# A change to a kernel

A Trainium2 kernel in raw Bass. Each change is traced through the code before it is run; then its result is given, and at the end why.

## The inputs

The reference program's inputs, by name, type and shape:

~~~text
x: float32 [4, 512, 512]
fside_BxS2xS2_0: float32 [4, 512, 512]
ctx_1024: float32 [4, 512, 256]
L0_attn_q_weight: float32 [512, 512]
L0_attn_k_weight: float32 [512, 512]
L0_attn_v_weight: float32 [512, 512]
L0_attn_o_weight: float32 [512, 512]
L0_attn_q_bias: float32 [512]
L0_attn_k_bias: float32 [512]
L0_attn_v_bias: float32 [512]
L0_attn_o_bias: float32 [512]
L0_ffn_router_w: float32 [8, 512]
L0_ffn_w1: float32 [2048, 512]
L0_ffn_b1: float32 [2048]
L0_ffn_w2: float32 [512, 2048]
L0_ffn_b2: float32 [512]
~~~

## The kernel

This version passes the check below. Parts that the changes do not touch are left out, as marked.

~~~python
from contextlib import ExitStack
import concourse.bass as bass
from concourse import mybir
F32, BF16, F16, U32 = mybir.dt.float32, mybir.dt.bfloat16, mybir.dt.float16, mybir.dt.uint32
ALU, ACT, AX = mybir.AluOpType, mybir.ActivationFunctionType, mybir.AxisListType
RMAX = bass.bass_isa.ReduceOp.max
P = 128
B, S, D = 4, 512, 512
T = B * S
NT = T // P
CT = D // P
HEADS, DH = 32, 16
CHUNK = 64
NC = T // CHUNK
GH = 4
NG = HEADS // GH
NI = B * NG
KB = S // P
# ... lines 19 to 32 left out
RING = 4
MROW = 48
Q_PARTS = (0, 0, 1)
K_PARTS = (0, 1, 0)
LOW = 64
ROW_UNIT = 2.0 ** 12
QK_TOP = 2.0 ** 12
QK_BOUND = 1400.0 * QMAX
class Own:
    def __init__(self, eng, sem):
        self.eng, self.sem, self.n = eng, sem, 0
    def __call__(self, ins):
        self.n += 1
        ins.then_inc(self.sem, 1)
        self.eng.wait_ge(self.sem, self.n)
def decoder_kernel(nc, x, fside, ctxw, wq, wk, wv, wo, wt, brows, router, w1, b1, w2, b2, out):
    ctx = ExitStack()
    with ctx:
        def sb(name, shape, dt=F32):
            return ctx.enter_context(nc.sbuf_tensor(name, shape, dt))
        def sem(name):
            return ctx.enter_context(nc.semaphore(name))
        def dram(name, shape, dt=F32):
            return nc.dram_tensor(name, shape, dt, kind="Internal").ap()
        slab = [sb(f"slab{i}", [P, 8192]) for i in range(5)]
        WB = sb("WB", [P, 4, CT, D], BF16)
        X = slab[0][:, :].rearrange("p (t d) -> p t d", d=D)
# ... lines 60 to 66 stand in the diff
        WI = slab[4][:, 4096:6144].bitcast(BF16).rearrange("p (r o d) -> p r o d", r=2, o=CT)
        WTMP = slab[4][:, 6144:8192].rearrange("p (o d) -> p o d", o=CT)
        V = slab[4][:, :].rearrange("p (b g k c) -> p b g k c", b=B, g=NG, k=KB)
        DGI = slab[2][:, 5120:7168].rearrange("p (m d) -> p m d", d=D)
        DGS = slab[2][:, 4096:5120].rearrange("p (m d) -> p m d", d=D)
        SWI = slab[3][:, 6144:7680].rearrange("p (m d) -> p m d", d=D)
        CBP = slab[3][:, 0:768].bitcast(BF16).rearrange("p (m d) -> p m d", d=D)
        DGO, SWIO = slab[4][:, 4352:4864], slab[4][:, 4864:5376]
        CBPO = slab[4][:, 4096:4352].bitcast(BF16)
        QP = slab[2][:, 4096:6144].bitcast(F16).rearrange("p (r h q) -> p r h q", r=RING, h=2)
        KP = slab[2][:, 6144:8192].bitcast(F16).rearrange("p (r h q) -> p r h q", r=RING, h=2)
        PROB = slab[3][:, :].rearrange("p (k h q) -> p k h q", k=KB, h=GH)
        CTX = slab[1][:, :].rearrange("p (g q) -> p g q", q=S)
        H2 = slab[1][:, :].rearrange("p (t d) -> p t d", d=D)
        DIN = (D, FFH)
        def tiles(n, lo, width, dt=F32):
            a = slab[n][:, lo:lo + (width * 4 if dt == F32 else width * 2)]
            a = a if dt == F32 else a.bitcast(dt)
            return a.rearrange("p (t d) -> p t d", t=4)
        def turned(n, lo, w):
            return slab[n][:, lo:lo + w * 2].bitcast(BF16).rearrange("p (i t) -> p i t", i=w // P)
        LSTEPS = 2 * B
        wbf = WB[:, :, :, :].rearrange("p a b c -> p (a b c)").bitcast(F32)
        def chain(n):
            return n % 2
# ... lines 92 to 126 left out
        EARLY = NI - RING
        ROWS_A = (B - 1) * NG * GH
# ... lines 129 to 131 left out
        identf, ones = sb("identf", [P, P]), sb("ones", [P, P])
# ... lines 133 to 135 left out
        VST = HB[:, 2:4].rearrange("p r (k h c) -> p r k h c", k=KB, h=GH)
        stats = sb("stats", [P, NT, 6])
        mv = sb("mv", [P, NT, 2])
        ve, rstd, half = sb("ve", [P, NT]), sb("rstd", [P, NT]), sb("half", [P, NT])
        sw, swi, wamax = sb("sw", [P, 4, CT]), sb("swi", [P, 4, CT]), sb("wamax", [P, CT])
        brow = sb("brow", [4, D])
        hot = sb("hot", [P, S], BF16)
# ... lines 143 to 146 left out
        s0col = sb("s0col", [P, NT])
# ... lines 148 to 150 left out
        NM = SWV[:, 144:144 + 16 * RING].rearrange("p (r n) -> p r n", r=RING)
# ... lines 152 to 200 left out
        LGT = route(S)
# ... lines 202 to 213 left out
        PS = ctx.enter_context(nc.psum_tensor("PS", [P, 8, 512], F32))
        WTRB = PS[:, 4:6, :].rearrange("p a b -> p (a b)").bitcast(BF16).rearrange("p (i o) -> p i o", i=CT)
        QKS = [dram(f"{n}_split", [3, NI, 2 * DH, 2, S], F16) for n in "qk"]
# ... lines 217 to 219 left out
        DEN = dram("denominators", [NI * GH, S])
        BCN = B * CT * (S // CHUNK)
        def bc(ap):
            return ap.unsqueeze(2).broadcast_to([P, ap.shape[1], CHUNK])
# ... lines 224 to 230 left out
        PASSES = ("bias", "scale", "round", "back")
# ... lines 232 to 239 left out
        dve_own, pool_own = sem("dve_own"), sem("pool_own")
# ... lines 241 to 250 left out
        qk_mm, qk_scaled, qk_h, qk_l = (sem(n) for n in ("qk_mm", "qk_scaled", "qk_h", "qk_l"))
        bound_ready, bounds_ready, scale_ready, kp_ready, identh_ready = (
            sem(n) for n in ("bound_ready", "bounds_ready", "scale_ready", "kp_ready", "identh_ready"))
        split_out = [sem(f"split_out{r}") for r in range(3)]
        v_mm, v_scaled = sem("v_mm"), sem("v_scaled")
        qk_in = [sem(f"qk_in{r}") for r in range(RING)]
# ... lines 257 to 267 left out
        l_xabs, l_wabs, l_h2, l_max, l_maxt, l_ratio, l_root, l_roots, l_row, l_xs, l_scale, l_xscaled, l_scaled, l_xq, l_wq, l_qt, l_rowt, l_out = (
            sem("l_" + n) for n in ("xabs", "wabs", "h2", "max", "maxt", "ratio", "root", "roots", "row", "xs", "scale", "xscaled", "scaled", "xq", "wq", "qt",
# ... lines 270 to 283 left out
        def steps(eng, body):
            for i in range(RING):
                body(i, i)
            with eng.Fori(1, NI // RING - 1) as n:
                for r in range(RING):
                    body(n * RING + r, r)
            for i in range(NI - RING, NI):
                body(i, i % RING)
        ORDER = [(0, 0), (1, 0), (0, 1), (1, 1), (2, 0), (2, 1), (3, 0), (3, 1)]
        DONE = {k: ORDER.index((k, 1)) for k in range(KB)}
# ... lines 294 to 307 left out
        def qk_banks(u):
            return 2 * (u % 2)
# ... lines 310 to 313 left out
        def early_pairs(u):
            first = sum(PAIRS_AT[:u])
            return list(enumerate(EARLY_PAIRS))[first:first + PAIRS_AT[u]]
        def exists(j):
            return not isinstance(j, int) or 0 <= j < NI
# ... lines 319 to 323 left out
        def wait(eng, semaphore, value):
            if not isinstance(value, int) or value > 0:
# ... lines 326 to 328 left out
        def _(sp):
            weights = (wq, wk, wv, wo)
            def load_w(m):
                sp.dma_start(WR[:, m % 2], weights[m].rearrange("(o p) d -> p o d", p=P)).then_inc(w_in[m], 16)
            def load_x(b):
                sp.dma_start(X[:, 4 * b:4 * b + 4], x[b].rearrange("(t p) d -> p t d", p=P)).then_inc(x_in[b], 16)
# ... lines 335 to 340 left out
            sp.dma_start(brow[:, :], brows).then_inc(b_in, 16)
            for m in (2, 3):
                sp.wait_ge(wi_ready, m - 1)
                load_w(m)
            for m in range(4):
                sp.dma_start(WT3[:, m] if m < 3 else WOT[:, :, :], wt[m].rearrange("(i p) o -> p i o", p=P)).then_inc(wt_in, 16)
            def load_qk(i, r):
                for a in range(2):
                    for m, dst in enumerate((QP, KP)):
                        src = QKS[m][:, bass.ds(i, 1), DH * a:DH * a + DH].rearrange("s i j h q -> j (s i) (h q)")
                        sp.dma_start(dst[LOW * a:LOW * a + MROW, r].rearrange("p h q -> p (h q)"),
                                     src).then_inc(qk_in[r], 16)
            def store_split(u):
                sp.wait_ge(qk_l, u + 1)
                half, m, o = u // 8, u % 2, u % 8 // 2
                for slot, part in enumerate((Q_PARTS, K_PARTS)[m]):
                    sp.dma_start(QKS[m][slot].rearrange("(b g) x h q -> (g x h) b q", b=B)[P * o:P * o + P, 2 * half:2 * half + 2],
                                 SPLIT[:, u % 3, part].rearrange("p (b q) -> p b q", b=2)).then_inc(split_out[u % 3], 16)
            def send_maxima(j, r):
                wait(sp, mt_copied, j + 1)
                for a in range(2):
                    sp.dma_start(QP[LOW * a + MROW:LOW * a + MROW + 2, r % RING].rearrange("c h (t q) -> c (h t) q", t=4),
                                 MT[16 * a:16 * a + 16, r % 2]).then_inc(mrow_in[r % 2], 16)
            for u in range(NT):
                store_split(u)
# ... lines 366 to 377 stand in the diff
            for r in range(3):
                sp.wait_ge(split_out[r], 48 * len(range(r, NT, 3)))
            def send_context(i, r):
                sp.wait_ge(cx_copied, i + 1)
                g = (i - r % 2) // 2 if isinstance(i, int) else (i - r % 2) * S
                for h in range(GH):
                    p0 = 64 * (r % 2) + DH * h
                    dst = CTX[p0:p0 + DH, g] if isinstance(i, int) else slab[1][p0:p0 + DH, bass.ds((i - r % 2) * (S // 2), S)]
                    sp.dma_start(dst, CXS[32 * h:32 * h + DH, r % 2]).then_inc(cx_out[r % 2], 16)
                sp.dma_start(DEN[bass.ds(i * GH, GH)], CXS[DH:P:32, r % 2]).then_inc(cx_out[r % 2], 16)
            def body(i, r):
                if exists(i + 3):
                    wait(sp, st_ready, 16 * i)
                    load_qk(i + 3, (r + 3) % RING)
                if exists(i + 1):
                    send_maxima(i + 1, r + 1)
                if not (isinstance(i, int) and i == 0):
                    send_context(i - 1, (r - 1) % RING)
                if isinstance(i, int) and i == EARLY:
                    sp.dma_start(DENS[0:ROWS_A], DEN[0:ROWS_A]).then_inc(den_in[0], 16)
            steps(sp, body)
            send_context(NI - 1, RING - 1)
            for c in cx_out:
                sp.wait_ge(c, 5 * 16 * (NI // 2))
            sp.dma_start(DENS[ROWS_A:P], DEN[ROWS_A:P]).then_inc(den_in[1], 16)
            sp.wait_ge(pv_done, KB * NI)
            for n in range(LSTEPS):
                if n >= 4:
                    sp.wait_ge(l_wq, n - 3)
                src = (fside, ctxw)[layer(n)][batch(n)]
                sp.dma_start(LW[chain(n)][layer(n)], src.rearrange("(o p) d -> p o d", p=P)).then_inc(lw_in[n % 4], 16)
            sp.wait_ge(l_wmax, LSTEPS)
            sp.dma_start(RWRAW[0:E], router).then_inc(rw_in, 16)
            sp.dma_start(b1col[:, :], b1.rearrange("(j p) -> p j", p=P), allow_slow_non_contiguous=True).then_inc(b12_in, 16)
            sp.dma_start(b2row, b2.unsqueeze(0).broadcast_to([P, D])).then_inc(b12_in, 16)
            sp.wait_ge(x2_done, 3)
            sp.dma_start(WRAW1, w1.rearrange("(c p) f -> p c f", p=P)).then_inc(w1_in, 16)
            for k, b in enumerate((0, 2, 1, 3)):
                sp.wait_ge(x2_done, k + 1)
                sp.dma_start(out[b].rearrange("(t p) d -> p t d", p=P), X[:, 4 * b:4 * b + 4]).then_inc(x2_out, 16)
            sp.wait_ge(logit_mm, B)
            sp.dma_start(WRAW2, w2.rearrange("(j p) o -> p j o", p=P)).then_inc(w2_in, 16)
            sp.wait_ge(y_out, 16 * ST)
        @block.gpsimd
        def _(pool):
# ... lines 423 to 426 left out
            own(nc.gpsimd.memset(half[:, :], -0.5))
            nc.gpsimd.memset(ones[:, :], 1.0).then_inc(consts, 1)
            own(nc.gpsimd.memset(rnd[:, 0:1], ROUND))
            nc.gpsimd.memset(rnd[:, 1:2], -ROUND).then_inc(consts, 1)
            def diagonal(dst, scale, signal):
                nc.gpsimd.tensor_tensor(dst.rearrange("p (o q) -> p o q", q=P),
                                        identf[:, :].unsqueeze(1).broadcast_to([P, CT, P]),
                                        scale.unsqueeze(2).broadcast_to([P, CT, P]), ALU.mult).then_inc(signal, 1)
# ... lines 435 to 442 left out
            def inv_std(lo, hi, k):
                pool.wait_ge(ve_ready, k)
                r, v, h = (by_chain(a[:, :])[:, :, lo:hi] for a in (rstd, ve, half))
# ... lines 446 to 458 left out
            for u in range(NT):
                pool.wait_ge(qk_h, u + 1)
                nc.gpsimd.tensor_tensor(SPLIT[:, u % 3, 1], XF[u % 3], SPLIT[:, u % 3, 0], ALU.subtract).then_inc(qk_l, 1)
            pool.wait_ge(v_scaled, NT)
            own(nc.gpsimd.memset(VST[:, :, :, :, DH:32], 1.0))
            def body(i, r):
                wait(pool, pv_done, KB * (i - 1))
                src = slab[4][:, bass.ds(i * (KB * 64), KB * 64)].rearrange("p (k h j) -> p k h j", k=KB, h=GH)
                for k in range(KB):
                    ins = nc.gpsimd.tensor_copy(VST[:, r % 2, k, :, 0:DH], src[:, k])
                ins.then_inc(vst_ready, 1)
                if isinstance(i, int) and i in (EARLY, EARLY + 1):
                    n = 64 * (i - EARLY)
                    nc.gpsimd.tensor_copy(SPREAD.rearrange("p (r j) -> p r j", j=DH)[:, n:n + 64],
                                          identf[:, n:n + 64].unsqueeze(2).broadcast_to([P, 64, DH])).then_inc(consts, 1)
# ... lines 474 to 489 left out
            def inv_std_of(b, k):
                pool.wait_ge(ve_ready, k)
                t = slice(KB * b, KB * b + KB)
                nc.gpsimd.tensor_tensor(rstd[:, t], ve[:, t], half[:, t], ALU.pow).then_inc(rstd_ready, 1)
# ... lines 494 to 512 left out
            for h in range(2):
                own(nc.gpsimd.tensor_copy(later[:, h].rearrange("p (t e) -> p t e", e=E),
                                          same.unsqueeze(1).broadcast_to([P, 2 * NT, E])))
# ... lines 516 to 521 left out
            def root_of_norm(k):
                pool.wait_ge(f_sum, k + 1)
                nc.gpsimd.tensor_tensor(froot[:, k:k + 1], froot[:, k:k + 1], half[:, 0:1], ALU.pow).then_inc(f_top, 1)
# ... lines 525 to 538 left out
        def _(dve):
# ... lines 540 to 551 left out
            def moments(lo, hi):
                for t in range(NT):
                    if lo <= t // KB % 2 < hi:
# ... lines 555 to 558 left out
            def moments_of(b):
                for t in range(KB * b, KB * b + KB):
                    ins = nc.vector.bn_aggr(mv[:, t], stats[:, t])
                own(ins)
                nc.vector.tensor_scalar(ve[:, KB * b:KB * b + KB], mv[:, KB * b:KB * b + KB, 1], LN_EPS, None,
# ... lines 564 to 589 left out
            def chunk_bias_parts(k, ps, scale, part, first=0):
                y = CBY[:, first:first + part.shape[1]]
                dve.wait_ge(cb_ready, k)
                own(nc.vector.tensor_tensor(y, ps, scale, ALU.mult))
# ... lines 594 to 599 left out
            def projection_scales():
                for m in range(2):
                    ins = nc.vector.tensor_tensor(AQ[:, m], s0[:, :].unsqueeze(1).broadcast_to([P, CT, NC]),
                                                  sw[:, m].unsqueeze(2).broadcast_to([P, CT, NC]), ALU.mult)
# ... lines 604 to 607 left out
            def scaled(u):
                half, m, o = u // 8, u % 2, u % 8 // 2
                dve.wait_ge(qk_mm, u + 1)
                if u >= 3:
                    dve.wait_ge(qk_l, u - 2)
                ps = PS[:, qk_banks(u):qk_banks(u) + 2].rearrange("p a (n k) -> p (a n) k", k=CHUNK)
                nc.vector.tensor_tensor(by_chunk(XF[u % 3]), ps, bc(AQ[:, m, o, 16 * half:16 * half + 16]),
                                        ALU.mult).then_inc(qk_scaled, 1)
            def quantise(k, bias_parts):
                s = small
                flat = {n: s[n][:, :] for n in s}
                def each_tile(ap):
                    return ap[:, :].rearrange("p (b n) -> p b n", b=B).unsqueeze(2).broadcast_to([P, B, CT, NC // B])
# ... lines 621 to 643 left out
                own(nc.vector.tensor_tensor(flat["mn"].rearrange("p (c b n) -> p c b n", b=B, c=CT), over_channels(s["cbias"]),
                                            s0i[:, :].rearrange("p (b n) -> p b n", b=B).unsqueeze(1).broadcast_to(
                                                [P, CT, B, NC // B]), ALU.mult))
                nc.vector.tensor_copy(CBX[k - 1].rearrange("p c (b g n) -> p (c b) g n", b=B, g=4),
                                      flat["mn"].rearrange("p (c n) -> p c n", n=NC // B).unsqueeze(2).broadcast_to(
                                          [P, CT * B, 4, NC // B]))
                for n, m in enumerate(((0, 1, 2), (3,))[k - 1]):
                    ins = nc.vector.tensor_scalar(PICKS[k - 1][n].rearrange("p (b g n) -> p b g n", b=B, g=4),
                                                  s0i[0:4, :].rearrange("p (b n) -> p b n", b=B).unsqueeze(2).broadcast_to(
                                                      [4, B, 4, NC // B]), identf[0:4, m:m + 1], None, ALU.mult)
                ins.then_inc(cbt_ready, 1)
                own(nc.vector.tensor_scalar(tm[:, :].bitcast(U32), tmaxb[:, :].bitcast(U32), 23, None, ALU.logical_shift_right))
                own(nc.vector.tensor_scalar(top_bits[:, :], tmaxb[:, :].bitcast(U32), MANTISSA, None, ALU.bitwise_and))
                own(nc.vector.tensor_tensor(four(s["inv"]), four(s["pw"]).bitcast(U32), each_tile(tm).bitcast(U32), ALU.subtract))
                own(nc.vector.tensor_tensor(four(s["sc"]), four(s["mx"]).bitcast(U32), each_tile(top_bits), ALU.is_gt))
                own(nc.vector.tensor_tensor(flat["sc"], flat["sc"], flat["inv"], ALU.add))
                own(nc.vector.tensor_scalar(flat["sc"], flat["sc"], -7.0, EXPONENT, ALU.max, ALU.mult))
                own(nc.vector.tensor_scalar(bits("inv"), flat["sc"], 127.0 * EXPONENT, None, ALU.add))
                own(nc.vector.tensor_scalar(tm[:, :], tmaxb[:, :], 1.0 / QMAX, None, ALU.mult))
                own(nc.vector.tensor_tensor(four(s["sc"]), four(s["inv"]), each_tile(tm), ALU.mult))
                own(nc.vector.tensor_scalar(flat["sc"], flat["sc"], 1e-9, None, ALU.max))
                own(nc.vector.reciprocal(flat["inv"], flat["sc"]))
                nc.vector.tensor_tensor(four(s["pws"]), four(s["sc"]), each_tile(s0i), ALU.mult).then_inc(qs_ready, 1)
                dve.wait_ge(qs_ready, k)
                def one_pass(kind, lo, hi):
                    part, v = quantised(lo, hi)
                    if kind == "bias":
                        own(nc.vector.tensor_tensor(v, v, bc(s["cbias"][:, lo:hi]), ALU.subtract))
                    if kind == "scale":
                        own(nc.vector.tensor_tensor(v, v, bc(s["inv"][:, lo:hi]), ALU.mult))
                    if kind == "round":
                        own(nc.vector.tensor_scalar(part, part, ROUND, ROUND, ALU.add, ALU.subtract))
                    if kind == "back":
                        nc.vector.tensor_tensor(by_chunk(QTF[:, CHUNK * lo:CHUNK * hi]), v, bc(s["pws"][:, lo:hi]),
                                                ALU.mult).then_inc(q_dve, 1)
                for kind in PASSES:
                    one_pass(kind, 0, Q_HALF)
                bias_parts()
                for u in range(2):
                    ins = nc.vector.tensor_copy(s0col[64 * u:64 * u + 64, :],
                                                s0[64 * u:64 * u + 64, :].rearrange("p (t u) -> p u t", u=2)[:, u])
                    own(ins)
                if k == 1:
                    projection_scales()
                for u, kind in enumerate(PASSES):
                    if k == 1:
                        scaled(u)
                    one_pass(kind, Q_HALF, Q_DVE)
            own(nc.vector.tensor_copy(COMB.rearrange("p (t j) -> p t j", j=8), identb[0:8, 0:8].unsqueeze(1).broadcast_to([8, 16, 8])))
            own(nc.vector.tensor_copy(GROUP.rearrange("p (b g j) -> p b g j", b=4, g=4),
                                      identf[0:4, 0:4].unsqueeze(1).unsqueeze(3).broadcast_to([4, 4, 4, 8])))
            dve.wait_ge(hot_mm, 2)
            nc.vector.tensor_copy(hot[:, :], PS[:, 7, :]).then_inc(hot_ready, 1)
            nc.vector.tensor_copy(below[:, :], PS[:, 6, 0:2]).then_inc(hot_ready, 1)
            for b in range(B):
                dve.wait_ge(x_in[b], 16)
                statistics(KB * b, KB * b + KB)
                if b < 2:
                    weight(b)
            bound_of_scores()
            moments(0, 2)
            weight(2)
            dve.wait_ge(rstd_ready, 1)
            normal_rows(1, range(NT))
            weight(3)
            for b in range(B):
                dve.wait_ge(rows_out, KB * (b + 1))
                extremes(b)
            def bias_parts():
                dve.wait_ge(swi_out, 1)
                chunk_bias_parts(1, PS[:, 4:6], SWI[:, 0:2], CBP[:, 0:2])
                chunk_bias_parts(1, PS[:, 7:8], SWI[:, 2:3], CBP[:, 2:3], 2)
            quantise(1, bias_parts)
            nc.vector.tensor_copy(identh, identf[:, :]).then_inc(identh_ready, 1)
            def maxima_of_pair(j, x, ring, bank):
# ... lines 719 to 721 left out
                if x == 7:
# ... lines 723 to 725 left out
                    nc.vector.tensor_scalar(MS_PARTS[:, 0], nm, 1.0 / ROW_UNIT, None, ALU.mult).then_inc(ms_ready, 1)
                    dve.wait_ge(ms_ready, 2 * j + 1)
                    nc.vector.scalar_tensor_tensor(MS_PARTS[:, 1], nm, 1.0 / ROW_UNIT, MS_PARTS[:, 0], ALU.mult,
# ... lines 729 to 733 left out
            for u in range(NT):
                if u >= len(PASSES):
                    scaled(u)
                early = early_pairs(u)
                for _, (j, x) in early[:1]:
# ... lines 739 to 741 left out
                for _, (j, x) in early[1:]:
                    maxima_of_pair(j, x, j, EARLY_BANK)
            def maxima(i, r):
                for j, ahead, x, n in pairs(i):
                    maxima_of_pair(j, x, (r + ahead) % RING, SBANKS[x % 2])
                    if n == TURN_STEP and exists(i + 1):
                        turned_maxima(i + 1, (r + 1) % RING, STBANK[TURN % 3])
                if isinstance(i, int) and i == NI - 2:
                    turned_maxima(i + 1, (r + 1) % RING, STBANK[TURN % 3])
# ... lines 751 to 764 left out
            def bias_parts():
                dve.wait_ge(swi_out, 3)
                chunk_bias_parts(2, PS[:, 7:8], SWIO.unsqueeze(1), CBPO.unsqueeze(1))
            quantise(2, bias_parts)
# ... lines 769 to 771 left out
            for t in range(NT):
# ... lines 773 to 775 left out
                nc.vector.scalar_tensor_tensor(HB[:, t % 4], PS[:, t % 4], s0col[:, t:t + 1], SWO[:, :],
# ... lines 777 to 782 left out
            for b in (0, 2):
                statistics(KB * b, KB * b + KB)
# ... lines 785 to 793 left out
            def weight_maxima(n):
                dve.wait_ge(l_wabs, n + 1)
                largest_of_tiles(LWM[chain(n)][:, 0:width(n)], absolute(ABSW, n), l_wmax)
# ... lines 797 to 818 left out
            def smooth(n):
                c, w = chain(n), width(n)
                for a, v in enumerate((xin(n), LW[c][layer(n)])):
                    dve.wait_ge(l_row, 2 * n + a + 1)
                    nc.vector.tensor_tensor(v, v, PS[:, 4 * c + 2 + a:4 * c + 3 + a, 0:w].broadcast_to([P, 4, w]),
# ... lines 824 to 841 left out
                    dve.wait_ge(l_silu, 2 * (n // 4) + c + 1)
                    own(nc.vector.tensor_tensor(LA[c], LH[c][:, :, 0:FFH], LH[c][:, :, FFH:D], ALU.mult))
                else:
                    b = batch(n)
                    dve.wait_ge(l_h, 4 * n + 4)
                    nc.vector.tensor_tensor(X[:, 4 * b:4 * b + 4], X[:, 4 * b:4 * b + 4], LH[c], ALU.add
                                            ).then_inc(x2_done, 1)
                    dve.wait_ge(x2_done, 2 * (n // 4) + c + 1)
                    if n < 6:
                        statistics(4 * b, 4 * b + 4)
            def prepare(n):
                scaled_maxima(n)
                if n + 1 < LSTEPS:
                    weight_maxima(n + 1)
                ratio(n)
                both_roots(n)
            def meanwhile(n):
                if n == 0:
                    statistics(3 * KB, 4 * KB)
                if n == 1:
                    moments(1, 2)
                if n in (2, 3):
                    second_norm(n + 2)
                if n in (4, 5):
# ... lines 866 to 873 stand in the diff
            for n in range(LSTEPS):
                smooth(n)
                if n:
                    product(n - 1)
                steps_of_rounding(n)
                if n and n - 1 not in (2, 3):
                    finish(n - 1)
                if n + 1 < LSTEPS:
                    prepare(n + 1)
                meanwhile(n)
            dve.wait_ge(rstd_ready, 4)
            normal_rows(2, NORM2[0:4])
            nc.vector.tensor_reduce(same, identf[:, :].rearrange("p (k e) -> p e k", e=E), AX.X, ALU.add).then_inc(same_ready, 1)
            own(nc.vector.memset(RWT, 0.0))
            dve.wait_ge(rwt_ready, 1)
            nc.vector.tensor_copy(RWT[:, :, 0:E], PS[:, 3, 0:CT * E].rearrange("p (c e) -> p c e", e=E)).then_inc(rwt_ready, 1)
            statistics(KB, 2 * KB)
            moments_of(1)
            normal_rows(2, NORM2[4:6], 4)
            product(LSTEPS - 1)
            finish(LSTEPS - 1)
            normal_rows(2, NORM2[6:8], 6)
            statistics(3 * KB, 4 * KB)
            moments_of(3)
# ... lines 898 to 918 left out
            nc.vector.tensor_tensor(LG, LG, mxl.unsqueeze(2).broadcast_to([P, NT, E]), ALU.subtract).then_inc(lg_ready, 1)
# ... lines 920 to 922 left out
            own(nc.vector.tensor_tensor(PR, PR, wgt.unsqueeze(2).broadcast_to([P, NT, E]), ALU.mult))
# ... lines 924 to 934 left out
            own(nc.vector.tensor_tensor(OH, iota8.unsqueeze(1).broadcast_to([P, 2 * NT, E]),
                                        idxf.rearrange("p k t -> p (k t)").unsqueeze(2).broadcast_to([P, 2 * NT, E]),
# ... lines 937 to 957 left out
            own(nc.vector.tensor_tensor(LG, iota8.unsqueeze(1).broadcast_to([P, NT, E]),
                                        tile.unsqueeze(2).broadcast_to([P, NT, E]), ALU.is_equal))
            nc.vector.tensor_tensor(TILE_META, LG.unsqueeze(3).broadcast_to([P, NT, E, RECORD]),
                                    META.unsqueeze(2).broadcast_to([P, NT, E, RECORD]), ALU.mult)
            for n in range(0, NT, 4):
                nc.vector.tensor_tensor(PLACE[:, n:n + 4], iotap.unsqueeze(1).broadcast_to([P, 4, P]),
                                        row[:, n:n + 4].unsqueeze(2).broadcast_to([P, 4, P]), ALU.is_equal
# ... lines 965 to 1025 left out
        def _(pe):
# ... lines 1027 to 1037 left out
            nc.tensor.matmul(PS[:, 7, :].rearrange("p (j c) -> p j c", c=CHUNK),
                             COMB,
                             identb[0:8, 0:8].unsqueeze(2).broadcast_to([8, 8, CHUNK]), start=True,
# ... lines 1041 to 1063 left out
            for m in range(3):
                pe.wait_ge(dgi_ready, m + 1)
                nc.tensor.matmul(PS[:, m, :], ones[:, :], DGI[:, m], start=True, stop=True).then_inc(swi_ready, 1)
            pe.wait_ge(dg_ready, 1)
            nc.tensor.matmul(PS[:, 4, :], ones[:, :], DGS[:, 0], start=True, stop=True).then_inc(swrow_ready, 1)
# ... lines 1069 to 1075 left out
                    ins = nc.tensor.matmul(PS[:, bank, :], PICKS[k - 1][n], brow[:, :], start=False, stop=True)
                ins.then_inc(cb_ready, 1)
            pe.wait_ge(swi_out, 1)
            pe.wait_ge(wt_in, 64)
            pe.wait_ge(b_in, 16)
            pe.wait_ge(swi_out, 2)
            chunk_bias(1, 0, (4, 5, 7))
            pe.wait_ge(hot_ready, 2)
            pe.wait_ge(q_dve, 1)
            def score_pair(j, x, ring, bank):
                if x == 0:
                    pe.wait_ge(qk_in[ring], j * (64 // RING) + (64 - 64 // RING * ring))
                p, t = x // 4, x % 4
                for a in range(2):
                    rows = slice(LOW * a, LOW * a + MROW)
                    ins = nc.tensor.matmul(PS[:, bank + a, :], QP[rows, ring, p, P * t:P * t + P], KP[rows, ring, p, :],
                                           start=True, stop=True)
                ins.then_inc(s_ready, 1)
            def turned_in(j, bank):
                pe.wait_ge(ms_ready, 2 * j + 2)
                nc.tensor.transpose(PS[0:32, bank, 0:64].bitcast(F16), MS, identh).then_inc(mt_ready, 1)
            def early_scores(n, j, x):
                wait(pe, s_free, n)
                score_pair(j, x, j, EARLY_BANK)
            def scores(i, r, lo, hi):
# ... lines 1101 to 1117 stand in the diff
                    pe.wait_ge(cbp_ready, 1)
                for q in range(2):
                    b = 2 * half + q
                    ins = nc.tensor.matmul(PS[:, qk_banks(u) + q, :], CBP[32 * b:32 * b + PARTS, m, P * o:P * o + P],
                                           hot[32 * b:32 * b + PARTS, :], start=False, stop=True)
                ins.then_inc(qk_mm, 1)
            def values(u):
                if u == TURN_AT + 1:
                    pe.wait_ge(mt_copied, 1)
                if u >= 2:
                    pe.wait_ge(v_scaled, u - 1)
                for i in range(CT):
                    nc.tensor.matmul(PS[:, 6 + u % 2, :], QT[:, u // 4, i, P * (u % 4):P * (u % 4) + P], WB[:, 2, i],
                                     start=i == 0, stop=False)
            def values_bias(u):
                r0, c0 = 32 * (u // KB), P * (u % KB)
                if u == 0:
# ... lines 1135 to 1153 stand in the diff
                    pe.wait_ge(v_scaled, u)
# ... lines 1155 to 1162 stand in the diff
            def turn_maxima_of(j, i):
                wait(pe, probs, 16 * i + TURN - 2)
                turned_in(j, STBANK[TURN % 3])
            def st_bank_free(i, t):
                n = st_turn(t) - 3
                if n < 0:
                    wait(pe, probs, 16 * (i - 1) + (14, 15, 13)[n + 3] + 1)
                elif n != TURN:
                    pe.wait_ge(probs, 16 * i + (n if n < TURN else n - 1) + 1)
                elif exists(i + 1):
                    pe.wait_ge(mt_copied, i + 2)
                else:
                    pe.wait_ge(probs, 16 * i + n - 2)
            def context(i, r, k, half):
                if half == 0:
                    pe.wait_ge(probs, 16 * i + 2 * DONE[k] + 2)
                    if k == 0:
                        pe.wait_ge(vst_ready, i + 1)
                        wait(pe, cx_copied, i)
                cols = slice(S // 2 * half, S // 2 * half + S // 2)
                for h in range(GH):
                    ins = nc.tensor.matmul(PS[32 * h:32 * h + 32, 6, cols], VST[:, r % 2, k, h, :], PROB[:, k, h, cols],
                                           start=k == half == 0, stop=k == KB - 1, skip_group_check=True)
                if half:
                    ins.then_inc(pv_done, 1)
            def body(i, r):
                if isinstance(i, int) and i == NI - 1:
                    pe.wait_ge(s_free, 8 * NI)
                for s, (k, p) in enumerate(ORDER):
# ... lines 1192 to 1194 left out
                    for a in range(2):
                        st_bank_free(i, 2 * s + a)
                        rows = slice(LOW * a, LOW * a + MROW + 2)
                        nc.tensor.matmul(PS[:, st_bank(2 * s + a), :], KP[rows, r, p, P * k:P * k + P], QP[rows, r, p, :],
                                         start=True, stop=True).then_inc(st_ready, 1)
                    if s < 4 and not (isinstance(i, int) and i == 0):
                        context(i - 1, (r - 1) % RING, 2 + s // 2, s % 2)
# ... lines 1202 to 1205 left out
                    if isinstance(i, int) and i == NI - 1 and s in SPREADS:
                        n = sum(SPREADS[q] for q in SPREADS if q < s)
                        spread(n, n + SPREADS[s])
            def spread(lo, hi):
                for n in range(lo, hi):
                    early = n < ROWS_A * DH // P
                    if n == 0 or n == ROWS_A * DH // P:
                        pe.wait_ge(consts, 6)
                        pe.wait_ge(rd_ready, 1 if early else 2)
# ... lines 1215 to 1218 left out
                    rows = ROWS_A if early else P
# ... lines 1220 to 1222 left out
            for k in (2, 3):
                for half in range(2):
                    context(NI - 1, RING - 1, k, half)
# ... lines 1226 to 1229 left out
            nc.tensor.matmul(PS[:, 6, :], ones[:, :], DGO, start=True, stop=True).then_inc(swi_ready, 1)
            chunk_bias(2, 3, (7,))
            pe.wait_ge(q_dve, 3)
            for t in range(NT):
# ... lines 1234 to 1238 left out
                for i in range(CT):
                    nc.tensor.matmul(PS[:, t % 4, :], QT[:, t // 4, i, P * (t % 4):P * (t % 4) + P], WB[:, 3, i], start=i == 0,
                                     stop=False)
                r0, c0 = 32 * (t // KB), P * (t % KB)
# ... lines 1243 to 1256 left out
            def in_every_row(bank, column):
                return nc.tensor.matmul(bank, column.broadcast_to([P, P]), identf[:, :], start=True, stop=True)
# ... lines 1259 to 1265 left out
            def turn(n, k):
# ... lines 1267 to 1271 left out
                for i in range(width(n) // P):
                    for t in range(4):
                        ins = nc.tensor.transpose(ps[:, S * i + P * t:S * i + P * t + P],
# ... lines 1275 to 1306 left out
            def logits(n):
                b = (0, 2, 1, 3)[n]
                pe.wait_ge(rows_out, NT + 4 * n + 4)
                for i in range(CT):
                    for q in range(KB):
# ... lines 1312 to 1326 left out
            nc.tensor.matmul(PS[:, 1, 1:2], ones[:, :], fsum[:, 1:2], start=True, stop=True)
            nc.tensor.matmul(PS[:, 1, 0:1], ones[:, :], fsum[:, 0:1], start=True, stop=False)
            nc.tensor.matmul(PS[:, 1, 0:1], ones[:, :], fsumb, start=False, stop=True).then_inc(f_mm, 1)
# ... lines 1330 to 1336 left out
            for h in range(2):
                ins = nc.tensor.matmul(PS[:, 5, 0:2 * NT * E], totals[:, h:h + 1].broadcast_to([P, P]), later[:, h], start=False,
# ... lines 1339 to 1344 left out
            nc.tensor.matmul(PS[:, 7, 0:NT], rank_totals[0:NT, 0:1].broadcast_to([NT, P]), strict[0:NT], start=False,
# ... lines 1346 to 1353 left out
            nc.tensor.matmul(PS[:, 4, 0:1], ones[:, :], fsum[:, 2:3], start=True, stop=True).then_inc(f_mm, 1)
            norm(3, ST // 2)
            pe.wait_ge(x_lo, ST // 2)
            for n in range(2 * FT):
# ... lines 1358 to 1366 left out
                for i in range(CT):
                    for a, b in HALVES:
                        ins = nc.tensor.matmul(PS[:, n % 4], W1T[:, a, i, P * j:P * j + P], XGT[:, b, i, S * h:S * h + S],
# ... lines 1370 to 1383 left out
        def _(act):
            def weight(m):
                act.wait_ge(wb_tr, m + 1)
                nc.scalar.activation(WB[:, m], WTRB, ACT.Copy).then_inc(wb_out, 1)
            def turned_rows(n, dst, bank):
                act.wait_ge(rows_tr, n + 1)
                nc.scalar.activation(dst, PS[:, bank].rearrange("p (c q) -> p c q", c=CT), ACT.Copy).then_inc(rows_out, 1)
# ... lines 1391 to 1393 left out
            def round_weight(m):
# ... lines 1395 to 1397 left out
                for o in range(CT):
                    nc.scalar.activation(WTMP[:, o], WR[:, m % 2, o], ACT.Identity, bias=rnd[:, 0:1],
                                         scale=swi[:, m, o:o + 1]).then_inc(w_scaled, 1)
# ... lines 1401 to 1404 left out
            def quantise(k):
# ... lines 1406 to 1408 left out
                for bias, scale in ((small["ind"], None), (None, small["inv"])):
                    if scale:
                        act.wait_ge(qs_ready, k)
                    for q in range(lo, hi):
                        part, _ = quantised(q, q + 1)
                        nc.scalar.activation(part, part, ACT.Identity, bias=bias[:, q:q + 1] if bias else rnd[:, 0:1],
                                             scale=scale[:, q:q + 1] if scale else 1.0).then_inc(q_step, 1)
                    count_q[0] += hi - lo
                    act.wait_ge(q_step, count_q[0])
                nc.scalar.activation(a, a, ACT.Identity, bias=rnd[:, 1:2]).then_inc(q_step, 1)
                count_q[0] += 1
                act.wait_ge(q_step, count_q[0])
                for q in range(lo, hi):
                    part, _ = quantised(q, q + 1)
                    ins = nc.scalar.activation(QTF[:, CHUNK * q:CHUNK * q + CHUNK], part, ACT.Copy,
                                               scale=small["pws"][:, q:q + 1])
                ins.then_inc(q_act, 1)
            count_q = [0]
            act.wait_ge(consts, 3)
            round_weight(0)
            round_weight(1)
            weight(0)
            weight(1)
            norm(1, range(NT))
            round_weight(2)
            round_weight(3)
            weight(2)
            weight(3)
            act.wait_ge(swi_ready, 3)
            nc.scalar.activation(SWI, PS[:, 0:3], ACT.Copy).then_inc(swi_out, 1)
# ... lines 1439 to 1458 stand in the diff
                nc.scalar.activation(CXS[:, r % 2], PS[:, 6, :], ACT.Copy).then_inc(cx_copied, 1)
# ... lines 1460 to 1465 stand in the diff
                    act.wait_ge(st_ready, 16 * i + t + 1)
                    if p == a == 0:
                        wait(act, pv_done, KB * (i - 1) + k + 1)
                    nc.scalar.activation(PROB[:, k, 2 * a + p], PS[:, st_bank(t), :], ACT.Exp,
                                         scale=score_scale).then_inc(probs, 1)
                    if t == 7 and not (isinstance(i, int) and i == 0):
                        copy_context(i - 1, (r - 1) % RING)
            steps(act, body)
            copy_context(NI - 1, RING - 1)
            act.wait_ge(swi_ready, 4)
            nc.scalar.activation(SWIO, PS[:, 6, :], ACT.Copy).then_inc(swi_out, 1)
            quantise(2)
            def silu(n):
                act.wait_ge(l_h, 4 * n + 4)
                gate = LH[chain(n)][:, :, 0:FFH]
                nc.scalar.activation(gate, gate, ACT.Silu).then_inc(l_silu, 1)
            def magnitude_of_w(n):
                act.wait_ge(lw_in[n % 4], 16 * (n // 4 + 1))
                if n:
                    act.wait_ge(l_wmax, n)
                nc.scalar.activation(absolute(ABSW, n), LW[chain(n)][layer(n)], ACT.Abs).then_inc(l_wabs, 1)
            def magnitude_of_x(n):
                before = 2 * (n // 4) + chain(n)
                act.wait_ge(l_h2, 4 * before + 4)
# ... lines 1490 to 1495 left out
            for n in range(LSTEPS):
# ... lines 1497 to 1504 left out
                for t in range(4):
                    nc.scalar.activation(LW[c][a][:, t], LW[c][a][:, t], ACT.Identity, bias=rnd[:, 0:1],
                                         scale=lin[c][:, 1, t:t + 1]).then_inc(l_scaled, 1)
# ... lines 1508 to 1510 left out
                nc.scalar.activation(ROWW[c], PS[:, 4 * c], ACT.Copy).then_inc(l_out, 1)
                xi = xin(n)
                for t in range(4):
                    nc.scalar.activation(xi[:, t], xi[:, t], ACT.Identity, bias=rnd[:, 0:1],
                                         scale=lin[c][:, 0, t:t + 1]).then_inc(l_xscaled, 1)
                act.wait_ge(l_xscaled, 4 * n + 4)
                nc.scalar.activation(LXQ[c][a], xi, ACT.Identity, bias=rnd[:, 1:2]).then_inc(l_xq, 1)
                for k, dst in ((1, LWT), (0, LXT)):
                    ps = PS[:, 4 * c + 2 * (1 - k):4 * c + 2 * (1 - k) + 2].rearrange("p a b -> p (a b)").bitcast(BF16)
                    act.wait_ge(l_qt, 2 * n + 2 - k)
                    nc.scalar.activation(dst[c][a], ps[:, 0:4 * width(n)].rearrange("p (i t) -> p i t", t=S),
                                         ACT.Copy).then_inc(l_out, 1)
            nc.scalar.activation(spare, rnd[:, 0:1], ACT.Exp, scale=0.0).then_inc(lg_exp, 1)
# ... lines 1524 to 1532 left out
            for k in range(4):
                nc.scalar.activation(W1T[:, 0, :, D * k:D * k + D], WRAW1[:, :, D * k:D * k + D], ACT.Copy,
                                     scale=fw[:, 0:1]).then_inc(wt_out, 1)
# ... lines 1536 to 1544 left out
            for n in range(2 * FT):
# ... lines 1546 to 1552 left out
                nc.scalar.activation(HB[:, n % 4], PS[:, n % 4], ACT.Gelu, bias=b1col[:, j:j + 1],
                                     scale=fback1).then_inc(gelu_done, 1)
                act.wait_ge(gelu_done, n + 1)
                nc.scalar.activation(HID[h][:, 0, j], HB[:, n % 4], ACT.Copy, scale=fhid).then_inc(gelu_out, 1)
                if n in (1, 3, 5, 7):
                    k = n // 2
                    act.wait_ge(f_scales, 3)
                    nc.scalar.activation(W2T[:, 0, 4 * k:4 * k + 4], WRAW2[:, 4 * k:4 * k + 4], ACT.Copy,
                                         scale=fw[:, 1:2]).then_inc(wt_out, 1)
# ... lines 1562 to 1589 left out
~~~

## The check

Each version is built for the chip and then run in the instruction-level simulator with its race detector on. The run must end, and the outputs must be finite and agree with the reference within bounds. A version can fail by a data race, a semaphore race, a deadlock, NaN or inf, wrong values, a read of memory that it has not written, or a refusal by the build. The simulator fills memory that was never written with NaN and refuses most reads of bytes that still belong to an earlier tile.

## Change 1, to the kernel above

~~~diff
--- before.py
+++ after.py
@@ -60,7 +60,7 @@
         HT = slab[1][:, :].rearrange("p (b c t) -> p b c t", b=B, c=CT)
         QT = slab[2][:, 0:4096].bitcast(BF16).rearrange("p (b c t) -> p b c t", b=B, c=CT)
         QTF = slab[2][:, 0:4096].bitcast(BF16)
-        XF = [slab[3][:, 1024 * n:1024 * n + 1024] for n in range(1, 4)]
+        XF = [slab[3][:, 1024 * n:1024 * n + 1024] for n in (3, 1, 2)]
         SPLIT = slab[3][:, 4096:7168].bitcast(F16).rearrange("p (r s t) -> p r s t", r=3, s=2)
         WT3 = slab[3][:, 0:6144].rearrange("p (m i o) -> p m i o", m=3, i=CT)
         WR = slab[4][:, 0:4096].rearrange("p (r o d) -> p r o d", r=2, o=CT)
@@ -366,12 +366,13 @@
                 if u == TURN_AT:
                     send_maxima(0, 0)
                 if u == 2:
-                    sp.wait_ge(kp_ready, 1)
+                    sp.wait_ge(kp_ready, 2)
                     sp.wait_ge(split_out[0], 48)
                     sp.wait_ge(split_out[1], 48)
                     load_qk(0, 0)
                     load_qk(1, 1)
                 if u == 7:
+                    sp.wait_ge(kp_ready, RING)
                     sp.wait_ge(split_out[2], 48)
                     sp.wait_ge(split_out[0], 48 * 2)
                     load_qk(2, 2)
@@ -866,8 +867,8 @@
                     finish(n - 2)
                 if n == 5:
                     moments(0, 1)
+            weight_maxima(0)
             second_norm(0)
-            weight_maxima(0)
             prepare(0)
             statistics(KB, 2 * KB)
             second_norm(1)
@@ -1101,17 +1102,16 @@
                 for j, ahead, x, n in pairs(i, lo, hi):
                     wait(pe, s_free, 8 * j + x - 1)
                     score_pair(j, x, (r + ahead) % RING, SBANKS[x % 2])
-            def projected(u):
+            def projected(u, q):
                 half, m, o = u // 8, u % 2, u % 8 // 2
                 if u == 8:
                     pe.wait_ge(q_dve, 2)
                     pe.wait_ge(q_act, 1)
                 if u >= 2:
                     pe.wait_ge(qk_scaled, u - 1)
-                for q in range(2):
-                    for i in range(CT):
-                        nc.tensor.matmul(PS[:, qk_banks(u) + q, :], WB[:, m, i, P * o:P * o + P], QT[:, 2 * half + q, i],
-                                         start=i == 0, stop=False)
+                for i in range(CT):
+                    nc.tensor.matmul(PS[:, qk_banks(u) + q, :], WB[:, m, i, P * o:P * o + P], QT[:, 2 * half + q, i],
+                                     start=i == 0, stop=False)
             def projected_bias(u):
                 half, m, o = u // 8, u % 2, u % 8 // 2
                 if u == 0:
@@ -1135,19 +1135,23 @@
                     pe.wait_ge(cbp_ready, 2)
                 nc.tensor.matmul(PS[:, 6 + u % 2, :], hot[r0:r0 + PARTS, c0:c0 + P], CBP[r0:r0 + PARTS, 2], start=False,
                                  stop=True).then_inc(v_mm, 1)
-            projected(0)
+            for q in range(2):
+                projected(0, q)
             values(0)
-            projected(1)
+            for q in range(2):
+                projected(1, q)
             projected_bias(0)
             projected_bias(1)
             values_bias(0)
             values(1)
             values_bias(1)
             for u in range(2, NT):
-                projected(u)
+                projected(u, 0)
+                for n, (j, x) in early_pairs(u - 1)[1:]:
+                    early_scores(n, j, x)
+                projected(u, 1)
                 projected_bias(u)
-                early = early_pairs(u)
-                for n, (j, x) in early[:1]:
+                for n, (j, x) in early_pairs(u)[:1]:
                     early_scores(n, j, x)
                 if u == TURN_AT:
                     pe.wait_ge(identh_ready, 1)
@@ -1155,8 +1159,6 @@
                     turned_in(0, TURN_BANK)
                 values(u)
                 values_bias(u)
-                for n, (j, x) in early[1:]:
-                    early_scores(n, j, x)
             pe.wait_ge(qk_scaled, NT)
             pe.wait_ge(v_scaled, NT)
             pe.wait_ge(s_free, len(EARLY_PAIRS))
@@ -1439,20 +1441,27 @@
             act.wait_ge(swrow_ready, 1)
             nc.scalar.activation(SWO[:, :], PS[:, 4], ACT.Copy).then_inc(swi_out, 1)
             quantise(1)
-            nc.scalar.activation(KP.rearrange("p r h q -> p (r h q)"), ones[:, 0:1].broadcast_to([P, RING * 2 * S]), ACT.Copy,
-                                 scale=ROW_UNIT).then_inc(kp_ready, 1)
+            def value_copy(u):
+                act.wait_ge(v_mm, u + 1)
+                nc.scalar.activation(V[:, u // KB, :, u % KB], PS[:, 6 + u % 2].rearrange("p (g c) -> p g c", g=NG), ACT.Copy,
+                                     scale=s0col[:, u:u + 1]).then_inc(v_scaled, 1)
+            def unit_rows(r):
+                nc.scalar.activation(KP[:, r].rearrange("p h q -> p (h q)"), ones[:, 0:1].broadcast_to([P, 2 * S]), ACT.Copy,
+                                     scale=ROW_UNIT).then_inc(kp_ready, 1)
+            for u in range(2):
+                value_copy(u)
             for u in range(NT):
                 act.wait_ge(qk_scaled, u + 1)
                 if u >= 3:
                     act.wait_ge(split_out[u % 3], 48 * (u // 3))
                 nc.scalar.activation(SPLIT[:, u % 3, 0], XF[u % 3], ACT.Copy).then_inc(qk_h, 1)
-                act.wait_ge(v_mm, u + 1)
-                nc.scalar.activation(V[:, u // KB, :, u % KB], PS[:, 6 + u % 2].rearrange("p (g c) -> p g c", g=NG), ACT.Copy,
-                                     scale=s0col[:, u:u + 1]).then_inc(v_scaled, 1)
+                if u >= 2:
+                    value_copy(u)
+                if 1 <= u <= RING:
+                    unit_rows(u - 1)
             act.wait_ge(scale_ready, 1)
             score_scale = act.alloc_register("score_scale")
             act.load(score_scale, qk_scale[0:1, 2:3].bitcast(mybir.dt.int32))
-            act.wait_ge(qk_l, NT)
             def copy_context(i, r):
                 act.wait_ge(pv_done, KB * i + KB)
                 wait(act, cx_out[r % 2], 40 * (i - r % 2))
@@ -1460,6 +1469,8 @@
             def body(i, r):
                 for t in range(16):
                     (k, p), a = ORDER[t // 2], t % 2
+                    if isinstance(i, int) and i == 0 and 1 <= t <= 3:
+                        act.wait_ge(qk_l, NT - 3 + t)
                     if isinstance(i, int) and i == 0 and t == 8:
                         for q in range(3):
                             act.wait_ge(split_out[q], 48 * len(range(q, NT, 3)))
~~~

### Trace

1. Hunks in order.
 - XF: slots 0, 1, 2 move from slab3 words 1024/2048/3072 to 3072/1024/2048.
 - SP: the `u == 2` wait on `kp_ready` becomes 2; at `u == 7` a wait for `RING` (4) is added.
 - DVE `meanwhile`: `weight_maxima(0)` moves ahead of `second_norm(0)`.
 - PE: `projected` is split by q. The later early scores of u-1 now sit between the two halves of `projected(u)`, touching PS banks 0-3 and the two banks from EARLY_BANK.
 - ACT: the one KP fill becomes four `unit_rows(r)` after u = 1..4. `value_copy(0)` and `value_copy(1)` run before the u loop, touching V, s0col and PS banks 6, 7. `act.wait_ge(qk_l, NT)` is removed.
 - ACT body: waits `qk_l >= NT - 3 + t` are added for i = 0, t = 1..3.

2. XF against PROB. Do the three staged waits cover what one wait of 16 covered? PROB offset is k*2048 + (2a+p)*512.
 - t=0 writes 0..511, below every XF slot.
 - t=1 (k0, head 2) writes 1024..1535, slot 1. Its last user is u=13, and the wait is 14.
 - t=2 (k1, head 0) writes 2048..2559, slot 2. Its last user is u=14, and the wait is 15.
 - t=3 writes 3072..3583, slot 0. Its last user is u=15, and the wait is 16.
 - t=4..7 fill the rest of words 0..4095 after the 16.
 - t=8 reaches 4096, where SPLIT begins, behind the `split_out` waits.
 Pool's `qk_l` follows its own wait on `qk_h`, so ACT's XF reads are covered too. CBP in words 0..767 is read by PE matmuls issued before the one that raises `st_ready` to 1. The Trainium skill's page "TensorE: Matmul & The Clock Gate" states that matmuls finish in program order. Closed.

3. XF first writes. `scaled(0)` now overwrites words 3072..4095, inside WT3. It waits for `qk_mm >= 1`, and PE issues `chunk_bias(1, 0, (4, 5, 7))` before `projected(0)`. In-order matmul completion covers those reads. Reuse of slot u%3 still waits for `qk_l >= u - 2`, for example 1 at u=3. Closed.

4. KP. `unit_rows(0)` follows u=1, `unit_rows(1)` follows u=2, and the last follows u=4. SP waits for 2 before `load_qk(0, 0)` and `load_qk(1, 1)`, and for 4 before `load_qk(2, 2)`. The body's `load_qk(3, 3)` comes later still. Each fill covers P partitions of its own ring slot, so every DMA lands after its fill. Does SP's wait for 2 starve ACT? ACT reaches `unit_rows(1)` after `qk_scaled` 3 and `v_mm` 3. Its first `split_out` wait is at u=3, on `split_out[0] >= 48`, which the store of u=0 satisfies. The value of PAIRS_AT[2] is left out, but early scores there need loads that SP issues once `kp_ready` is 2. If PE's u=2 iteration held an early score before `values(2)`, ACT would wait for `v_mm` 3 before filling slot 1: a cycle. The printed lines do not show whether it does.

5. PE order. `projected(u, 0)` waits for `qk_scaled >= u - 1`. The later early scores of u-1 now follow it, while DVE waits for them after `scaled(u - 1)`, which gives `qk_scaled` = u. At u=8 `q_dve` 2 is raised by DVE's last quantise pass, before DVE's u loop. No cycle there. After u=15, `early_pairs(15)[1:]` has no issuer, yet `pe.wait_ge(s_free, len(EARLY_PAIRS))` counts every pair. That hangs only if PAIRS_AT[15] exceeds 1, and that table is left out. The two-bank accumulation is otherwise unchanged: each q opens its own bank with `i == 0` and the bias matmul closes it.

6. `weight_maxima(0)` first. It waits for `l_wabs >= 1` from ACT's `magnitude_of_w(0)`. Where ACT issues that call relative to the norm copies is in omitted lines, so this cannot be settled.

7. `value_copy(0)` early. It reads bank 6, writes V and reads `scale=s0col[:, u:u + 1]`. Who writes s0col, and what orders the read after it? The writer is DVE in `quantise`: `ins = nc.vector.tensor_copy(s0col[64 * u:64 * u + 64, :], ...)`, then `own(ins)`, in the lines straight after `bias_parts()`. Before the change, `value_copy(0)` followed `act.wait_ge(qk_scaled, 1)`. That semaphore rises in `scaled(0)`, called after both s0col copies and `projection_scales()`, so it carried the ordering. Now only `act.wait_ge(v_mm, u + 1)` stands before the read.

8. Does `v_mm` >= 1 imply s0col is written? PE's path to it is:
 - `pe.wait_ge(q_dve, 1)`, raised by the "back" pass of `one_pass(kind, 0, Q_HALF)`, before `bias_parts()`;
 - `projected(0)`, `values(0)`, `projected(1)`, with no `qk_scaled` or `v_scaled` wait for u < 2;
 - `projected_bias(0)`, `cbp_ready` >= 1;
 - `values_bias(0)`, `cbp_ready` >= 2, then the increment of `v_mm`.
 The increments of `cbp_ready` are in omitted lines. The two calls inside `bias_parts`, the first filling `CBP[:, 0:2]` and the second `CBP[:, 2:3]`, match PE's waits of 1 for m = 0, 1 and 2 for m = 2. On that reading both increments precede the s0col copies in DVE order. PE therefore learns of DVE only up to the end of `bias_parts()`, and `v_mm` passes on no more than that.

9. Does ACT learn of s0col otherwise? ACT's preceding `quantise(1)` waits for `qs_ready`, raised before the DVE passes, and for its own `q_step`. The first `qk_scaled` wait now comes after both early copies. ACT's program order says nothing about DVE's progress. `value_copy(1)` has the same gap: `values(1)` and `values_bias(1)` add no wait on DVE after `bias_parts()`. From u=2 the read follows `qk_scaled >= 3`, so it is safe. Thus the first two s0col columns are read by ACT with no order against the DVE writes of all NT columns.

10. Could a different first symptom win? If ACT overtakes DVE the bytes are unwritten NaN. If DVE is ahead, the data is right but the pair remains unordered. The race detector has cause to report if DVE is ahead, a read of unwritten memory can be the failure if ACT is, and the point comes at the start of the projections, before the possible early-score or `weight_maxima` hangs would be met. A hang at u=2 would also come after `value_copy(0)`.

11. Weighing. XF, PROB and KP close for data. The PAIRS_AT questions and the `weight_maxima` order stay open on omitted lines. The fault met first is the s0col read in `value_copy(0)`, which lost the `qk_scaled` wait that ordered it after DVE's copies. It is unordered on every schedule unless an omitted `cbp_ready` increment sits after those copies, which the pairing of calls and waits makes unlikely. The forecast is a data race on s0col between DVE and ACT.

Verdict before the run: it fails with a data race (chance of passing: 13 in 100).

### Result

The version failed with a data race.

~~~text
RaceCondition: Single-core race (core 0)
READ(s0col) without proper synchronization with prior op WRITE(s0col) which is DVE instruction #126, but this READ is only synchronized with DVE instructions through #125.
Prior Instruction I-1125 : DVE TensorCopy out=[dt.float32@s0col_set:[[16, 64], [1, 16]]] in=[dt.float32@s0_set:[[32, 64], [2, 16]]]  update:S[dve_own]++1
Current Instruction I-6419 : ACT Activation wait:S[v_mm]>=1 out=[dt.float32@slab4_set:[[8192, 128], [256, 8], [1, 64]]] in=[dt.float32@PS_set+3072:[[4096, 128], [1, 512]], 0, dt.float32@s0col_set:[[16, 128], [1, 1]], 0] func=ActivationFunctionType.Copy  update:S[v_scaled]++1
~~~

## Trying a fix

Steps 7 to 9 found it: the message's I-6419 is `value_copy(0)`, waiting only for `v_mm` 1; I-1125, DVE instruction #126, writes `s0col`, while ACT knows DVE through #125. One `qk_scaled` wait before both early copies restores the order and keeps them early.

~~~diff
--- before.py
+++ after.py
@@ -1449,4 +1449,5 @@
                 nc.scalar.activation(KP[:, r].rearrange("p h q -> p (h q)"), ones[:, 0:1].broadcast_to([P, 2 * S]), ACT.Copy,
                                      scale=ROW_UNIT).then_inc(kp_ready, 1)
+            act.wait_ge(qk_scaled, 1)
             for u in range(2):
                 value_copy(u)
~~~

`scaled(0)` raises `qk_scaled` only after `own` has awaited both `s0col` writes, so both copies are ordered. No cycle arises: `scaled(0)` needs `qk_mm` 1, which PE reaches without `v_scaled`. Faults that the race may have hidden remain: an early pair at u=2 or a second one at u=15, through the left-out `PAIRS_AT`, and the moved `weight_maxima(0)`. Passing is likelier than not. Chance of passing: 77 in 100.

The patched version passed the check.

The run confirms that the added wait orders both early copies and that the left-out tables bring no deadlock here; the patched version was not run on a chip. It cures the fault. The copies now also await `projection_scales()` and `scaled(0)`, giving up overlap with both, but stay ahead of the first `SPLIT` write. A semaphore raised by the `s0col` copies would order less. No hunk was tested alone.

## Why change 1 failed

The rule comes from the Trainium skill: engines synchronise only through semaphores, and unsynchronised access to the same memory is a real hazard. Before the change, the loop's `act.wait_ge(qk_scaled, u + 1)` protected these reads. A chip could be harmed: after `cbp_ready` 2, likely raised ahead of the `s0col` copies, only the last bias matmul need separate PE from `v_mm`, so ACT may read unwritten scales (not run).

The trace in hindsight. The forecast was right; steps 7, 8 and 9 decided it. One detail of step 1 is wrong: the swapped `weight_maxima(0)` and `second_norm(0)` stand one level out from the body of `meanwhile`, in the DVE block itself, and nothing later rests on this. Step 8 rested on left-out `cbp_ready` increments, and the "through #125" of the message supports its guess. Steps 4 and 5 left PAIRS_AT open, and step 6 left ACT's order open. The patched version keeps those lines and ends, so in the simulator there is no cycle at u=2, no unissued pair after u=15 and no hang at `weight_maxima(0)`.

To carry over. When an instruction is moved ahead of a wait on its engine, check each operand, small scale columns included, for a writer that only that wait ordered. Then follow the remaining semaphore back to the exact producer instruction it covers.
